# A change to a kernel

A Trainium2 kernel in raw Bass. Each change is traced through the code before it is run; then its result is given, and at the end why.

## The inputs

From the reference program:

~~~python
kernel_name = 'mk_seq_preln_d4_jaxref_r8_07a5ff'
~~~

The reference program's inputs, by name, type and shape:

~~~text
L0_attn_x: float32 [16, 256, 128]
L0_attn_Wqkv: float32 [384, 128]
L0_attn_Wproj: float32 [128, 128]
L0_attn_bproj: float32 [128]
L0_ffn_w_gate: int32 [384, 128]
L0_ffn_w_up: int32 [384, 128]
L0_ffn_w_down: int32 [128, 384]
L1_attn_Wqkv: float32 [128, 384]
L1_attn_bqkv: float32 [384]
L1_attn_Wout: float32 [128, 128]
L1_attn_bout: float32 [128]
L1_ffn_router_w: float32 [16, 128]
L1_ffn_correction_bias: float32 [16]
L1_ffn_gate_w: float32 [16, 128, 32]
L1_ffn_up_w: float32 [16, 128, 32]
L1_ffn_down_w: float32 [16, 32, 128]
L1_ffn_shared_gate_w: float32 [256, 128]
L1_ffn_shared_up_w: float32 [256, 128]
L1_ffn_shared_down_w: float32 [128, 256]
L2_attn_in_proj_w: float32 [128, 128]
L2_attn_conv_w: float32 [128, 1, 4]
L2_attn_conv_b: float32 [128]
L2_attn_W_q: float32 [128, 128]
L2_attn_W_k: float32 [128, 128]
L2_attn_W_v: float32 [128, 128]
L2_attn_W_alpha: float32 [128, 128]
L2_attn_b_alpha: float32 [128]
L2_attn_W_beta: float32 [128, 128]
L2_attn_b_beta: float32 [128]
L2_attn_out_proj_w: float32 [128, 128]
L2_ffn_W1: float32 [512, 128]
L2_ffn_b1: float32 [512]
L2_ffn_W2: float32 [128, 512]
L2_ffn_b2: float32 [128]
L3_attn_Wr: float32 [128, 2]
L3_attn_br: float32 [2]
L3_attn_step_bias: float32 [3]
L3_attn_ln1_g: float32 [128]
L3_attn_ln1_b: float32 [128]
L3_attn_ln2_g: float32 [128]
L3_attn_ln2_b: float32 [128]
L3_attn_ls1: float32 [128]
L3_attn_ls2: float32 [128]
L3_attn_Wqkv: float32 [128, 384]
L3_attn_Wout: float32 [128, 128]
L3_attn_Wgate: float32 [128, 128]
L3_attn_Win_ssm: float32 [128, 256]
L3_attn_conv_w: float32 [128, 1, 4]
L3_attn_conv_b: float32 [128]
L3_attn_Wout_ssm: float32 [128, 128]
L3_attn_Wg: float32 [128, 8]
L3_attn_W1: float32 [8, 128, 256]
L3_attn_W2: float32 [8, 256, 128]
L3_attn_W3: float32 [8, 128, 256]
L3_ffn_router_kernel_DE: float32 [128, 8]
L3_ffn_kernel_gating_EDF: float32 [8, 128, 256]
L3_ffn_kernel_up_EDF: float32 [8, 128, 256]
L3_ffn_kernel_down_EFD: float32 [8, 256, 128]
~~~

## The kernel

This version passes the check below. Parts that the changes do not touch are left out, as marked.

~~~python
from contextlib import ExitStack
import numpy as np
import concourse.bass as bass
from concourse import mybir
F32 = mybir.dt.float32
F32R = mybir.dt.float32r
BF16 = mybir.dt.bfloat16
I32 = mybir.dt.int32
ALU = mybir.AluOpType
ACT = mybir.ActivationFunctionType
AX = mybir.AxisListType
P = 128
BATCH, T, C = 16, 256, 128
TILES = BATCH * T // P
BLK = 512
NBLK = BATCH * T // BLK
H, HD = 16, 8
LN_EPS = 1e-5
BIG = 1e30
# ... lines 20 to 31 stand in the diff
    "const": [("ident", 128), ("low", 128), ("upinc", 128), ("gt", 128), ("lvl", 7 * 128), ("bd8", 128), ("bd64", 128),
              ("isl", 2), ("code16", 16), ("code4", 4), ("sel16", 512)],
    "maskc": [("i100", 128), ("mnat", 512)],
}
INTS = 3 * 384
PRIMED = ("kept", "logits_ready", "logits_read", "five_read")
class Signal:
    def __init__(self, sem, per, base):
        self.sem, self.per, self.base = sem, per, base
    def at(self, it, k=None):
        return self.base + it * self.per + (self.per if k is None else k)
# ... lines 43 to 53 left out
class Kernel:
    def __init__(self, nc, ctx, dram):
        self.nc, self.ctx, self.dram = nc, ctx, dram
        self.nsem = 0
        self.events = {}
        self.phases = []
        self.ps = ctx.enter_context(nc.psum_tensor("ps", [P, 8, 512], F32))
        self.X = self.sb("X", [P, TILES, C])
# ... lines 62 to 70 stand in the diff
        at = 4096
        for name in ("l0", "l1a", "l1f"):
            self.alloc_pack(name, self.region[:, at:at + width[name]])
            at += width[name]
# ... lines 75 to 77 left out
        self.alloc_pack("l3m", self.scr2[:, 0:width["l3m"]])
        self.alloc_pack("l3f", self.region[:, 4096:4096 + width["l3f"]])
        self.mpack = self.sb("w_mask", [P, 640], BF16)
        self.neghalf = self.sb("neghalf", [P, 64])
        self.stats = self.sb("stats", [P, 4, 6])
        self.mv = self.sb("mv", [P, 4, 2])
        self.vare = self.sb("vare", [P, 4])
        self.rstd = self.sb("rstd", [P, 4])
        self.xn = self.sb("xn", [P, 4, C])
        self.logits = self.sb("logits", [P, TILES, 16])
        self.combine = self.sb("combine", [P, TILES, 16])
# ... lines 89 to 92 left out
        self.ready = {n: self.sem("weights_ready_" + n) for n in ("l1a", "l3a")}
        self.phase_end = self.sem("phase_end")
    def sb(self, name, shape, dt=F32):
        return self.ctx.enter_context(self.nc.sbuf_tensor(name, shape, dt))
# ... lines 97 to 99 left out
    def signals(self, blocks, **per):
        found = {}
        for name, n in per.items():
            if name not in self.events:
                self.events[name] = [self.sem(name), 1 if name in PRIMED else 0]
            sem, base = self.events[name]
            found[name] = Signal(sem, n, base)
# ... lines 107 to 109 left out
        at, views = 0, {}
# ... lines 111 to 115 left out
    def carve(self, *shapes, base=None):
        out, at = [], 0
        base = self.scr if base is None else base
        for s in shapes:
            n = int(np.prod(s))
            v = base[:, at:at + n]
            if len(s) == 2:
                v = v.rearrange("p (a b) -> p a b", b=s[1])
            elif len(s) == 3:
                v = v.rearrange("p (a b c) -> p a b c", b=s[1], c=s[2])
            elif len(s) == 4:
# ... lines 127 to 132 stand in the diff
        pool.tensor_tensor(self.neghalf[:, 62:63], self.neghalf[:, 60:61], self.neghalf[:, 61:62], ALU.add)
        pool.drain()
    def add_phase(self, **engines):
        self.phases.append(engines)
# ... lines 137 to 143 left out
def bc(ap, shape):
    return ap.broadcast_to(shape)
class Norm:
    def __init__(self, k, tiles, bank, router=None, tail_t=None, scale=None, shift=None, src=None):
        self.k, self.J, self.bank, self.router, self.tail_t = k, tiles, bank, router, tail_t
        self.scale, self.shift, self.src = scale, shift, src
# ... lines 150 to 176 left out
    def pool(self, pool, it):
# ... lines 178 to 183 left out
        if self.router is not None:
            pool.wait_ge(self.e["xt_ready"].sem, self.e["xt_ready"].at(it))
            k.step(pool)
            pool.tensor_copy(k.XT[:, bass.ts(it, self.J * P)], self.tail_t).then_inc(self.e["kept"].sem, 1)
# ... lines 188 to 205 left out
    def act(self, act, it):
# ... lines 207 to 217 left out
        if self.scale is None:
            act.activation(dst, src, ACT.Copy).then_inc(self.e["xt_ready"].sem, 1)
        else:
            act.activation(dst, src, ACT.Identity, bias=self.shift, scale=self.scale).then_inc(self.e["xt_ready"].sem, 1)
# ... lines 222 to 228 left out
def phase_setup(k):
    nc = k.nc
    ln = Norm(k, 4, 0)
    def sp(sp):
        for name in ("const", "l0"):
            sp.dma_start(k.wload[name], k.dram[name]).then_inc(k.arrive[name], 16)
        sp.dma_start(k.X[:, :, :], k.dram["x"]).then_inc(k.arrive["x"], 16)
# ... lines 236 to 259 left out
    k.add_phase(sp=sp, pool=pool, dve=dve, act=act, pe=pe)
def phase_linear_attention(k):
    nc, ps, w, cst = k.nc, k.ps, k.w["l0"], k.w["const"]
    e = k.signals(NBLK, xs_ready=1, q_ready=1, kv_ready=1, neg_ready=2, exp_ready=2, phi_ready=1, v_ready=1,
# ... lines 264 to 270 stand in the diff
        return ap.rearrange("p (b t) c -> p b t c", b=2)
    def pool(pool):
        pool.memset(vb[:, :, 128:129], 1.0)
        def body(it):
# ... lines 275 to 277 left out
            pool.tensor_copy(xs, k.XT[:, bass.ts(it, BLK)]).then_inc(e["xs_ready"].sem, 1)
            ln.pool(pool, it)
        over(pool, NBLK, body)
    def pe(pe):
        pe.wait_ge(k.arrive["l0"], 16)
        def body(it, late):
            if begun(it):
                pe.wait_ge(e["phi_ready"].sem, e["phi_ready"].at(it - 1))
            pe.matmul(ps[:, 0, :], w["wq"], k.XT[:, bass.ts(it, BLK)], start=True, stop=True).then_inc(e["q_ready"].sem, 1)
# ... lines 287 to 307 left out
            if begun(it):
                pe.wait_ge(e["proj_read"].sem, e["proj_read"].at(it - 1))
            for j in range(4):
                ins = pe.matmul(ps[:, 6, j * P:(j + 1) * P], oT[:, j * P:(j + 1) * P], w["wproj"], start=True, stop=True)
            ins.then_inc(e["proj_ready"].sem, 1)
        over_late(pe, NBLK, body, lambda it: ln.pe(pe, it))
    def act(act):
        def body(it, late):
# ... lines 316 to 323 left out
            act.activation(vb[:, :, 0:128].rearrange("p (b t) c -> p b t c", b=2), kpart(128),
                           ACT.Copy).then_inc(e["v_ready"].sem, 1)
        over_late(act, NBLK, body, lambda it: ln.act(act, it))
    def dve(dve):
        dve.wait_ge(k.arrive["l0"], 16)
        def body(it):
# ... lines 330 to 352 left out
            if begun(it):
                dve.wait_ge(e["proj_ready"].sem, e["proj_ready"].at(it - 1))
            dve.tensor_tensor(oT, ps[:, 4, :], rden, ALU.mult).then_inc(e["norm_ready"].sem, 1)
            dve.wait_ge(e["proj_ready"].sem, e["proj_ready"].at(it))
            dve.tensor_tensor(tmp, ps[:, 6, :].rearrange("p (j c) -> p j c", c=P),
                              w["bproj"].rearrange("p (a c) -> p a c", a=1).broadcast_to([P, 4, P]),
                              ALU.add).then_inc(e["proj_read"].sem, 1)
# ... lines 360 to 366 left out
def phase_ffn(k, w, chunks, per_y, func=ACT.Silu, b1=None, comb_t=None, routed=0, comb=None, finish=None, ln=None,
              pre=None, store=None):
    nc, ps = k.nc, k.ps
# ... lines 370 to 374 left out
    sil, hT, acc, hu, tmp = k.carve((2, 512), (2, 512), (4, 128), (512,), (4, 128))
    gate, up, down = w
    def pe(pe):
        if pre:
            pre(pe)
        def gu(it, c):
# ... lines 381 to 397 left out
            if c < routed:
                pe.matmul(ps[:, 6, :], k.w["const"]["sel16"][0:16, c * P:(c + 1) * P],
                          comb_t[0:16, bass.ts(it, BLK)], start=True, stop=True).then_inc(e["spread"].sem, 1)
# ... lines 401 to 423 left out
        def late(it):
            if ln:
                ln.pe(pe, it)
                if ln.router is not None:
                    ln.pe_route(pe, it)
# ... lines 429 to 452 left out
        def late(it):
            if ln:
                ln.act(act, it)
                if ln.router is not None:
                    ln.act_route(act, it)
        over_late(act, NBLK, body, late)
    def dve(dve):
        def body(it):
# ... lines 461 to 471 left out
            for c in range(chunks):
                if gated:
# ... lines 474 to 480 left out
                    if c < routed:
                        dve.tensor_tensor(hu, ps[:, s, :], sil[:, c % 2, :], ALU.mult)
                        dve.drain()
                        dve.wait_ge(e["spread"].sem, e["spread"].at(it, c + 1))
# ... lines 485 to 525 left out
def spread_last(ap, m):
    return ap.rearrange("p (n a) -> p n a", a=1).broadcast_to([P, ap.shape[1], m])
def phase_route_groups(k, comb_t):
    nc, ps, cst, w = k.nc, k.ps, k.w["const"], k.w["l1f"]
    e = k.signals(1, bounded=1, score_exp=1, combined=1)
    t = k.signals(NBLK, staged=1, comb_turned=1, comb_kept=1)
    expn, score, sb, eq, picked, sel, top, gs, g1, g2, geq, stage = k.carve(
        (32, 16), (32, 16), (32, 16), (32, 16), (32, 16), (32, 16), (256,), (32, 4), (32, 4), (32, 4), (32, 4), (4, 16))
    def act(act):
        act.wait_ge(e["bounded"].sem, e["bounded"].at(0))
        act.activation(expn, expn, ACT.Exp, scale=-1.0).then_inc(e["score_exp"].sem, 1)
        def body(it):
            act.wait_ge(t["comb_turned"].sem, t["comb_turned"].at(it))
            act.activation(comb_t[0:16, bass.ts(it, BLK)], ps[0:16, 0, :], ACT.Copy).then_inc(t["comb_kept"].sem, 1)
# ... lines 540 to 550 left out
    def pool(pool):
        pool.wait_ge(e["combined"].sem, e["combined"].at(0))
        def body(it):
# ... lines 554 to 556 left out
            pool.tensor_copy(stage, k.combine[:, bass.ts(it, 4), :]).then_inc(t["staged"].sem, 1)
        over(pool, NBLK, body)
    def dve(dve):
        dve.wait_ge(k.arrive["l1f"], 16)
# ... lines 561 to 601 left out
def phase_route_two(k, renormalise):
    cst = k.w["const"]
# ... lines 604 to 614 left out
    def dve(dve):
        dve.tensor_reduce(top[:, 0:TILES], k.logits[:, :, 0:8], AX.X, ALU.max)
        dve.drain()
        dve.tensor_tensor(v, k.logits[:, :, 0:8], spread_last(top[:, 0:TILES], 8),
                          ALU.subtract).then_inc(e["shifted"].sem, 1)
# ... lines 620 to 631 left out
        if soft:
            dve.tensor_reduce(pair[:, 1, :], v, AX.X, ALU.max)
            dve.drain()
            dve.tensor_tensor(pair[:, 0, :], pair[:, 1, :], pair[:, 0, :], ALU.subtract).then_inc(s["gap_ready"].sem, 1)
# ... lines 636 to 648 left out
        else:
# ... lines 650 to 653 left out
            dve.tensor_reduce(top[:, 0:TILES], sel, AX.X, ALU.add)
# ... lines 655 to 657 left out
            dve.reciprocal(top[:, TILES:2 * TILES], top[:, 0:TILES])
            dve.drain()
            dve.tensor_tensor(k.combine[:, :, 0:8], sel, spread_last(top[:, TILES:2 * TILES], 8), ALU.mult)
    k.add_phase(act=act, dve=dve)
def over_staged(eng, n, body, late, stages):
    body(0, lambda stage: None)
    with eng.Fori(1, n) as it:
        body(it, lambda stage: late(it - 1, stage))
    for stage in range(stages):
        late(n - 1, stage)
# ... lines 668 to 681 stand in the diff
        return ps[:, n // 2, (n % 2) * 256:(n % 2) * 256 + 256]
# ... lines 683 to 688 stand in the diff
            pool.drain()
            pool.tensor_scalar(bm[:, 0:4], w["bq"], cst["isl"][:, 0:1], None, ALU.mult)
            pool.tensor_scalar(bm[:, 4:8], w["bk"], cst["isl"][:, 1:2], None, ALU.mult)
        else:
            pool.memset(bm, 0.0)
        pool.drain().then_inc(k.ready[name], 1)
        def body(it, late):
            if begun(it):
                pool.wait_ge(e["proj_in"].sem, e["proj_in"].at(it - 1))
            k.step(pool)
            pool.tensor_copy(xs, k.XT[:, bass.ts(it, 256)]).then_inc(e["xs_ready"].sem, 1)
            late(0)
        over_staged(pool, BATCH, body, lambda it, stage: ln.pool(pool, it), 1)
    def pe(pe):
        pe.wait_ge(k.ready[name], 1)
        pe.wait_ge(k.arrive["mask"], 16)
        pe.wait_ge(k.arrive["l1f"], 16)
        def scores(it, u):
            g, b = u // 2, 2 * (u % 2)
            for qt in range(2):
                for a in range(2):
                    r = slice(64 * (u % 2) + 32 * a, 64 * (u % 2) + 32 * a + 32)
                    ins = pe.matmul(ps[:, b + a, qt * 256:(qt + 1) * 256], qa[r, g, qt * P:(qt + 1) * P], ka[r, g, :],
                                    start=True, stop=not causal)
                if causal:
                    for a in range(2):
                        ins = pe.matmul(ps[:, b + a, qt * 256:(qt + 1) * 256], i100, mnat[:, qt * 256:(qt + 1) * 256],
                                        start=False, stop=True)
            ins.then_inc(e["nat_ready"].sem, 1)
        def turn(it, h):
            u, a = h // 2, h % 2
            if h >= 2:
                pe.wait_ge(e["low_ready"].sem, e["low_ready"].at(it, h - 1))
            for kt in range(2):
                for qt in range(2):
                    at = kt * 256 + qt * P
                    ins = pe.transpose(ps[:, 4 + a, at:at + P], Pn[:, u % 2, a, qt * 256 + kt * P:qt * 256 + (kt + 1) * P],
# ... lines 726 to 740 stand in the diff
            if begun(it):
                pe.wait_ge(e["prob_ready"].sem, e["prob_ready"].at(it - 1, 7))
            for n in range(8):
                if n == 4 and begun(it):
                    pe.wait_ge(e["prob_ready"].sem, e["prob_ready"].at(it - 1))
                wn = (w["wq"] if n % 2 == 0 else w["wk"])[:, (n // 2) * P:(n // 2 + 1) * P]
                ins = pe.matmul(proj(n), wn, x, start=True, stop=True)
                if n % 2:
                    ins.then_inc(e["proj_in"].sem, 1)
            late(0)
            pe.wait_ge(e["xs_ready"].sem, e["xs_ready"].at(it))
            for t in range(2):
                ins = pe.matmul(values_ps[:, t * P:(t + 1) * P], xs[:, t * P:(t + 1) * P], w["wv"], start=True,
                                stop=not biased)
                if biased:
                    ins = pe.matmul(values_ps[:, t * P:(t + 1) * P], cst["upinc"][0:1, :], w["bv"][0:1, :], start=False,
                                    stop=True)
            ins.then_inc(e["proj_in"].sem, 1)
            pe.wait_ge(e["split_ready"].sem, e["split_ready"].at(it, 2))
            scores(it, 0)
            pe.wait_ge(e["split_ready"].sem, e["split_ready"].at(it, 4))
            scores(it, 1)
            late(1)
            for u in range(8):
                pe.wait_ge(e["prob_ready"].sem, e["prob_ready"].at(it, u + 1))
                if u < 6:
                    scores(it, u + 2)
                if u == 0:
                    pe.wait_ge(e["split_ready"].sem, e["split_ready"].at(it))
                for h in (2 * u, 2 * u + 1):
# ... lines 771 to 781 stand in the diff
                values(it, 14)
# ... lines 783 to 797 stand in the diff
                ln.pe(pe, it)
            if stage == 4:
                ln.pe_route(pe, it)
        over_staged(pe, BATCH, body, late, 5)
    def act(act):
        act.wait_ge(k.ready[name], 1)
        def exponentials(it, h):
# ... lines 805 to 807 left out
            if u >= 2:
                act.wait_ge(e["prob_turned"].sem, e["prob_turned"].at(it, h - 3))
            for qt in range(2):
                ins = act.activation(Pn[:, u % 2, a, qt * 256:(qt + 1) * 256],
                                     ps[:, 2 * (u % 2) + a, qt * 256:(qt + 1) * 256], ACT.Exp,
                                     bias=nf[:, u % 2, qt, a:a + 1], accum_out=sums[:, qt, h:h + 1])
            if a == 1:
                ins.then_inc(e["prob_ready"].sem, 1)
        def body(it, late):
            for n in range(8):
                if n % 2 == 0:
                    act.wait_ge(e["proj_in"].sem, e["proj_in"].at(it, n // 2 + 1))
                    if n >= 4:
                        act.wait_ge(e["split_ready"].sem, e["split_ready"].at(it, n // 2 - 1))
                side = 4 * (n % 2) + n // 2
                act.activation(th[:, n % 4, :], proj(n), ACT.Identity, bias=bm[:, side:side + 1],
                               scale=cst["isl"][:, n % 2:n % 2 + 1]).then_inc(e["half_ready"].sem, 1)
# ... lines 825 to 832 stand in the diff
            exponentials(it, 1)
            for h in range(H):
                if h < H - 2:
                    exponentials(it, h + 2)
# ... lines 837 to 845 stand in the diff
                if h == 15:
# ... lines 847 to 854 stand in the diff
                ln.act_route(act, it)
        over_staged(act, BATCH, body, late, 3)
    def dve(dve):
        dve.wait_ge(k.ready[name], 1)
        def maxima(it, u):
            dve.wait_ge(e["nat_ready"].sem, e["nat_ready"].at(it, u + 1))
            b = 2 * (u % 2)
            dve.tensor_reduce(nf[:, u % 2].rearrange("p q a -> p a q"),
                              ps[:, b:b + 2, :].rearrange("p a (q s) -> p a q s", q=2), AX.X, ALU.max,
                              negate=True).then_inc(e["max_ready"].sem, 1)
        def body(it, late):
            late(0)
            for n in range(8):
                dve.wait_ge(e["half_ready"].sem, e["half_ready"].at(it, (n | 1) + 1))
                dst = (ka if n % 2 else qa)[:, n // 2, :]
                b = zero[:, 0:1] if not biased else (w["bk"] if n % 2 else w["bq"])[:, n // 2:n // 2 + 1]
                ins = dve.scalar_tensor_tensor(dst, proj(n), b, th[:, n % 4, :].bitcast(F32), ALU.add, ALU.subtract)
# ... lines 872 to 879 stand in the diff
            for u in range(8):
                if u < 6:
# ... lines 882 to 888 stand in the diff
                if u == 4:
                    late(3)
# ... lines 891 to 903 stand in the diff
                ln.stats(dve, it)
            if stage == 3:
                ln.normalise(dve, it)
        over_staged(dve, BATCH, body, late, 4)
    k.add_phase(pool=pool, pe=pe, act=act, dve=dve)
def conv_taps(dve, c, x, cw, cb):
    dve.tensor_scalar(c, x, cw[:, 3:4], cb, ALU.mult, ALU.add)
    for n in range(1, 4):
        dve.drain()
        dve.scalar_tensor_tensor(c[:, :, n:T], x[:, :, 0:T - n], cw[:, 3 - n:4 - n], c[:, :, n:T], ALU.mult, ALU.add)
# ... lines 914 to 916 left out
def phase_delta_inputs(k, qkv, alpha, beta):
    nc, ps, w = k.nc, k.ps, k.w["l2a"]
    e = k.signals(NBLK, xp_ready=1, conv_ready=1, conv_gate=1, xc_ready=1, five_ready=1, gates_ready=1,
                  gates_kept=1, squares=1, norms_ready=1, inverse_norms=1, five_read=1)
    c, sg, xc, gz, sq, n2, rn, ab = k.carve(
# ... lines 922 to 945 left out
        def late(it):
            act.wait_ge(e["five_ready"].sem, e["five_ready"].at(it))
            act.activation(sq, ps[:, 1:5, 0:256], ACT.Square).then_inc(e["squares"].sem, 1)
            act.wait_ge(e["gates_ready"].sem, e["gates_ready"].at(it))
            act.activation(gz, gz, ACT.Sigmoid).then_inc(e["gates_kept"].sem, 1)
# ... lines 951 to 961 left out
            conv_taps(dve, two(c), two(ps[:, 0, :]), w["cw"], w["cb"])
# ... lines 963 to 967 left out
        def late(it):
            dve.wait_ge(e["five_ready"].sem, e["five_ready"].at(it))
            dve.tensor_tensor(gz[:, 1], tiles4(ps[:, 5, :]), row4(w["bb"]), ALU.add)
            dve.wait_ge(e["squares"].sem, e["squares"].at(it))
            dve.tensor_tensor(gz[:, 0], ps[:, 1:5, 384:512], row4(w["ba"]), ALU.add).then_inc(e["gates_ready"].sem, 1)
            dve.tensor_reduce(n2.rearrange("p a b -> p (a b)"), sq.rearrange("p a (b d) -> p (a b) d", d=64), AX.X, ALU.add)
            dve.drain()
            dve.tensor_scalar(n2, n2, 1e-24, None, ALU.max).then_inc(e["norms_ready"].sem, 1)
            dve.wait_ge(e["gates_kept"].sem, e["gates_kept"].at(it))
            dve.tensor_reduce(ab, gz.rearrange("p a j (h d) -> p (a j h) d", d=64), AX.X, ALU.add)
            dve.drain()
            dve.tensor_scalar(alpha[:, bass.ts(it, 4), :], ab[:, 0:8].rearrange("p (j h) -> p j h", h=2), 1.0 / 64, None,
                              ALU.mult)
            dve.tensor_scalar(beta[:, bass.ts(it, 4), :], ab[:, 8:16].rearrange("p (j h) -> p j h", h=2), 1.0 / 64, None,
                              ALU.mult)
            dve.tensor_scalar(ab[:, 8:16], ab[:, 8:16], 1.0 / 64, None, ALU.mult)
            dve.drain()
            dve.wait_ge(e["inverse_norms"].sem, e["inverse_norms"].at(it))
            for j in range(4):
                t = it * 4 + j
                dve.tensor_tensor(qkv[:, t, 0:256].rearrange("p (b d) -> p b d", d=64),
                                  ps[:, 1 + j, 0:256].rearrange("p (b d) -> p b d", d=64), spread_last(rn[:, j, :], 64),
                                  ALU.mult)
                ins = dve.tensor_tensor(qkv[:, t, 256:384].rearrange("p (b d) -> p b d", d=64),
                                        ps[:, 1 + j, 256:384].rearrange("p (b d) -> p b d", d=64),
                                        spread_last(ab[:, 8 + 2 * j:10 + 2 * j], 64), ALU.mult)
            ins.then_inc(e["five_read"].sem, 1)
            dve.drain()
        over_late(dve, NBLK, body, late)
    k.add_phase(pe=pe, act=act, pool=pool, dve=dve)
def phase_decays(k, alpha, la, gam):
    ps, cst = k.ps, k.w["const"]
# ... lines 1000 to 1007 left out
    def pe(pe):
# ... lines 1009 to 1011 left out
        pe.matmul(ps[:, 0, 64:128], cst["gt"], flat, start=True, stop=True).then_inc(e["log_sums"].sem, 1)
    k.add_phase(dve=dve, act=act, pe=pe)
def phase_delta_rule(k, qkv, beta, la, gam):
    nc, ps, cst, w = k.nc, k.ps, k.w["const"], k.w["l2a"]
# ... lines 1016 to 1024 left out
    at = [0]
# ... lines 1026 to 1036 left out
    U, S, R, QS, O, oT, tmp = more(4, 128), more(2, 128), more(2, 128), more(2, 128), more(4, 128), more(512,), more(4, 128)
    bv, wk = nat[:, :, 3, :], None
# ... lines 1039 to 1044 left out
    def pool(pool):
        def body(it):
# ... lines 1047 to 1067 left out
            pool.tensor_tensor(ratio, ratio, row4(cst["upinc"], 8), ALU.mult).then_inc(e["ratio_ready"].sem, 1)
            ln.pool(pool, it)
        over(pool, NBLK, body)
    def pe(pe):
        def body(it, late):
            pe.wait_ge(e["copied"].sem, e["copied"].at(it))
            if begun(it):
                pe.wait_ge(e["proj_read"].sem, e["proj_read"].at(it - 1))
# ... lines 1076 to 1144 left out
            pe.wait_ge(e["oT_kept"].sem, e["oT_kept"].at(it))
            for t in range(4):
                ins = pe.matmul(ps[:, 6, t * P:(t + 1) * P], oT[:, t * P:(t + 1) * P], w["wout"], start=True, stop=True)
            ins.then_inc(e["proj_ready"].sem, 1)
        over_late(pe, NBLK, body, lambda it: ln.pe(pe, it))
    def act(act):
        def body(it, late):
            act.wait_ge(e["qk_turned"].sem, e["qk_turned"].at(it))
            act.activation(kqT.rearrange("p t n c -> p t (n c)"), ps[:, 0:4, 0:384], ACT.Copy).then_inc(e["qk_kept"].sem, 1)
# ... lines 1154 to 1160 left out
            act.activation(U.rearrange("p (b c) d -> p c b d", c=2)[:, 0], tiles4(ps[:, 0, 0:256]),
                           ACT.Copy).then_inc(e["u0_kept"].sem, 1)
            act.wait_ge(e["u1_ready"].sem, e["u1_ready"].at(it))
            act.activation(U.rearrange("p (b c) d -> p c b d", c=2)[:, 1], tiles4(ps[:, 3, 0:256]),
                           ACT.Copy).then_inc(e["u1_kept"].sem, 1)
            act.wait_ge(e["o_turned"].sem, e["o_turned"].at(it))
            act.activation(oT, ps[:, 5, :], ACT.Copy).then_inc(e["oT_kept"].sem, 1)
        over_late(act, NBLK, body, lambda it: ln.act(act, it))
    def dve(dve):
        def body(it):
# ... lines 1171 to 1192 left out
                        dve.tensor_tensor(Xm[:, us, :], row4(cst["ident"]), T1[:, us, :], ALU.subtract)
                        ins = dve.tensor_tensor(XTm[:, us, :], row4(cst["ident"]), tiles4(ps[:, 3 * hf + 2, :]), ALU.subtract)
# ... lines 1195 to 1201 left out
            dve.tensor_tensor(S, tiles4(ps[:, 1, 0:256]), row4(cst["bd64"], 2), ALU.mult).then_inc(e["s_kept"].sem, 1)
# ... lines 1203 to 1210 left out
            dve.tensor_tensor(R, bv.rearrange("p (b c) d -> p c b d", c=2)[:, 1], R, ALU.subtract).then_inc(e["rhs_ready"].sem, 1)
# ... lines 1212 to 1217 left out
            dve.wait_ge(e["proj_ready"].sem, e["proj_ready"].at(it))
            xb = k.X[:, bass.ts(it, 4), :]
            dve.tensor_tensor(xb, xb, tiles4(ps[:, 6, :]), ALU.add)
            dve.drain().then_inc(e["proj_read"].sem, 1)
# ... lines 1222 to 1224 left out
def phase_ternary(k, names):
    ps, cst, w = k.ps, k.w["const"], k.w["l2f"]
# ... lines 1227 to 1256 left out
def phase_mix_inputs(k, xp, ssm, gate, wsum, rest):
    nc, ps, w, cst = k.nc, k.ps, k.w["l3a"], k.w["const"]
    e = k.signals(NBLK, xs_ready=1, xz_ready=1, nat_in=1, z_gate=1, g_gate=1, r_biased=1, r_kept=1,
                  conv_ready=1, conv_gate=1, ssm_in=1, ssm_out=1, ssm_read=1, gg_used=1)
    xs, c, sg, zg, u, gg, r, al, hl, tm = k.carve(
        (512,), (512,), (512,), (512,), (512,), (4, 128), (4, 4), (4, 1), (3, 4), (4, 4))
    def pool(pool):
        def body(it):
# ... lines 1265 to 1267 left out
            pool.tensor_copy(xs, k.XT[:, bass.ts(it, BLK)]).then_inc(e["xs_ready"].sem, 1)
# ... lines 1269 to 1283 left out
        def late(it):
            pe.wait_ge(e["ssm_in"].sem, e["ssm_in"].at(it))
            for j in range(4):
                ins = pe.matmul(ps[:, 4, j * P:(j + 1) * P], u[:, j * P:(j + 1) * P], w["wssm"], start=True, stop=True)
            ins.then_inc(e["ssm_out"].sem, 1)
# ... lines 1289 to 1305 left out
            conv_taps(dve, two(c), two(ps[:, 0, :]), w["cw"], w["cb"])
# ... lines 1307 to 1311 left out
            dve.tensor_tensor(r[:, :, 1:4], tm[:, :, 1:2].broadcast_to([P, 4, 3]), row4(w["sb"]), ALU.add)
# ... lines 1313 to 1338 left out
        def late(it):
            dve.wait_ge(e["ssm_out"].sem, e["ssm_out"].at(it))
            for j in range(4):
                ins = dve.tensor_scalar(ssm[:, it * 4 + j, :], ps[:, 4, j * P:(j + 1) * P],
                                        rest[:, bass.ds(it * 4 + j, 1)], None, ALU.mult)
            ins.then_inc(e["ssm_read"].sem, 1)
        over_late(dve, NBLK, body, late)
    k.add_phase(pe=pe, act=act, pool=pool, dve=dve)
def eight_layers(nc, dram):
    with ExitStack() as ctx:
        k = Kernel(nc, ctx, dram)
        region = lambda at, n: k.region[:, at:at + n * TILES].rearrange("p (t c) -> p t c", t=TILES)
        X = k.X
        phase_setup(k)
        phase_linear_attention(k)
        def add_y(bias=None):
            def finish(dve, it, acc, tmp, e):
                y = tiles4(k.ps[:, 4, :])
                xb = X[:, bass.ts(it, 4), :]
                if bias is None:
                    dve.tensor_tensor(xb, xb, y, ALU.add)
                else:
                    dve.tensor_tensor(tmp, y, row4(bias), ALU.add)
                    dve.drain()
                    dve.tensor_tensor(xb, xb, tmp, ALU.add)
# ... lines 1364 to 1366 left out
        phase_ffn(k, (w[:, 0:384], w[:, 384:768], w[:, 768:1152]), 3, 3, finish=add_y(), ln=Norm(k, 4, 7))
        def add_attention(dve, it, y, tmp, e):
            dve.tensor_tensor(tmp, y, row4(k.w["l1a"]["bout"], 2), ALU.add).then_inc(e["proj_read"].sem, 1)
            dve.drain()
# ... lines 1371 to 1379 stand in the diff
        phase_ffn(k, (w["gate"], w["up"], w["down"]), 6, 6, routed=4, comb_t=comb_t, finish=add_y(), ln=Norm(k, 4, 7))
        qkv = region(0, 384)
        heads = lambda at: k.small[:, at:at + 64].rearrange("p (t h) -> p t h", h=2)
# ... lines 1383 to 1397 left out
        def blend(dve, it, y, tmp, e):
            tl = bass.ts(it, 2)
            dve.tensor_tensor(tmp, y, gate[:, tl, :], ALU.mult).then_inc(e["proj_read"].sem, 1)
            dve.drain()
            dve.tensor_tensor(tmp, tmp, ssm[:, tl, :], ALU.add)
            dve.drain()
            dve.tensor_tensor(tmp, tmp, row4(w["ls1"], 2), ALU.mult)
            dve.drain()
# ... lines 1406 to 1412 stand in the diff
            dve.tensor_tensor(acc, acc, row4(w["ls2"]), ALU.mult)
            dve.drain()
            dve.tensor_tensor(acc, acc, xp[:, bass.ts(it, 4), :], ALU.add)
            dve.drain()
            for j in range(4):
                dve.scalar_tensor_tensor(X[:, it * 4 + j, :], acc[:, j, :], k.small[:, bass.ds(320 + it * 4 + j, 1)],
                                         X[:, it * 4 + j, :], ALU.mult, ALU.add)
# ... lines 1420 to 1427 left out
        tail4 = k.scr2[:, 8192:8704]
# ... lines 1429 to 1436 left out
        def store(e):
            def sp(sp):
                def body(it):
                    sp.wait_ge(e["rows_done"].sem, e["rows_done"].at(it))
                    sp.dma_start(dram["out"][:, bass.ts(it, 4), :], X[:, bass.ts(it, 4), :]).then_inc(k.stored, 16)
# ... lines 1442 to 1499 left out
def rows(a):
    return np.broadcast_to(np.asarray(a).reshape(1, -1), (P, np.asarray(a).size))
def chunked(w):
    n = w.shape[0] // P
    return w.reshape(n, P, w.shape[1]).transpose(1, 0, 2).reshape(P, -1)
def heads_four(w):
    m = w.reshape(w.shape[0], 4, 4, 1, HD)
# ... lines 1507 to 1512 stand in the diff
    c = {"ident": i == j, "low": i >= j, "upinc": i <= j, "gt": i > j}
    c["lvl"] = np.concatenate([(i // (2 * n) == j // (2 * n)) & (i % (2 * n) >= n) & (j % (2 * n) < n)
                               for n in (1, 2, 4, 8, 16, 32, 64)], 1)
    c["bd8"] = i // 8 == j // 8
    c["bd64"] = i // 64 == j // 64
    c["isl"] = np.stack([(np.arange(P) % 32) // 8 >= 2, ((np.arange(P) % 32) // 8) % 2 == 1], 1)
    c["code16"] = rows(16 - np.arange(16))
    c["code4"] = rows(4 - np.arange(4))
    e = np.arange(P)[:, None]
    c["sel16"] = (e < 16) & (e == np.arange(512)[None, :] // 32)
    out = np.concatenate([np.asarray(c[n], f) for n, _ in PACK["const"]], 1)
    q, s = np.arange(P)[:, None], np.arange(T)[None, :]
    m = [np.where(i == j, 100.0, 0.0)]
    m += [np.where(s > q + P * t, -100.0, 0.0) for t in range(2)]
    return out, np.concatenate(m, 1).astype(np.float32)
def layout(x):
    a = {n: np.asarray(v) for n, v in x.items()}
    g = lambda n: a[n]
    w = {}
    qkv = g("L0_attn_Wqkv").T
# ... lines 1533 to 1539 stand in the diff
                    gate=np.concatenate([flat(g("L1_ffn_gate_w")), g("L1_ffn_shared_gate_w").T], 1),
                    up=np.concatenate([flat(g("L1_ffn_up_w")), g("L1_ffn_shared_up_w").T], 1),
                    down=np.concatenate([chunked(g("L1_ffn_down_w").reshape(512, P)),
                                         chunked(g("L1_ffn_shared_down_w").T)], 1))
    w["l2a"] = dict(win=g("L2_attn_in_proj_w").T, cw=g("L2_attn_conv_w").reshape(P, 4),
                    cb=g("L2_attn_conv_b").reshape(P, 1),
                    w5=np.concatenate([g("L2_attn_W_" + n).T for n in ("q", "k", "v", "alpha", "beta")], 1),
                    ba=rows(g("L2_attn_b_alpha")), bb=rows(g("L2_attn_b_beta")), wout=g("L2_attn_out_proj_w").T)
    w["l2f"] = dict(w1=g("L2_ffn_W1").T, w2=chunked(g("L2_ffn_W2").T), b1=g("L2_ffn_b1").reshape(4, P).T,
                    b2=rows(g("L2_ffn_b2")))
    n = "L3_attn_"
    qkv = g(n + "Wqkv")
    w["l3a"] = dict(wr=g(n + "Wr"), br=rows(g(n + "br")), sb=rows(g(n + "step_bias")),
                    g1=g(n + "ln1_g").reshape(P, 1), be1=g(n + "ln1_b").reshape(P, 1),
# ... lines 1554 to 1560 stand in the diff
    w["l3f"] = dict(router=g("L3_ffn_router_kernel_DE"), gate=flat(g("L3_ffn_kernel_gating_EDF")),
                    up=flat(g("L3_ffn_kernel_up_EDF")), down=chunked(g("L3_ffn_kernel_down_EFD").reshape(2048, P)))
    out = {name: np.ascontiguousarray(np.concatenate([d[n] for n, _ in PACK[name]], 1)) for name, d in w.items()}
    out["wint"] = np.ascontiguousarray(np.concatenate([g("L0_ffn_w_gate").T, g("L0_ffn_w_up").T,
                                                       chunked(g("L0_ffn_w_down").T)], 1))
    out["x"] = np.ascontiguousarray(g("L0_attn_x").reshape(TILES, P, C).transpose(1, 0, 2))
    out["const"], out["mask"] = constants()
    return out
def kernel(**inputs):
# ... lines 1570 to 1577 left out
    dram["out"] = nc.dram_tensor("out", (P, TILES, C), F32, kind="ExternalOutput").ap()
# ... lines 1579 to 1582 left out
~~~

## The check

Each version is built for the chip and then run in the instruction-level simulator with its race detector on. The run must end, and the outputs must be finite and agree with the reference within bounds. A version can fail by a data race, a semaphore race, a deadlock, NaN or inf, wrong values, a read of memory that it has not written, or a refusal by the build. The simulator fills memory that was never written with NaN and refuses most reads of bytes that still belong to an earlier tile.

## Change 1, to the kernel above

~~~diff
--- before.py
+++ after.py
@@ -20,12 +20,12 @@
 EXP_MIN = -85.0
 PACK = {
     "l0": [("wq", 128), ("wkv", 256), ("wproj", 128), ("bproj", 128)],
-    "l1a": [("wq", 512), ("wk", 512), ("wv", 128), ("wout", 128), ("bq", 4), ("bk", 4), ("bv", 128), ("bout", 128)],
+    "l1a": [("wq", 512), ("wk", 512), ("wv", 128), ("wout", 256), ("bq", 4), ("bk", 4), ("bv", 128), ("bout", 128)],
     "l1f": [("router", 16), ("bias", 16), ("gate", 768), ("up", 768), ("down", 768)],
     "l2a": [("win", 128), ("cw", 4), ("cb", 1), ("w5", 640), ("ba", 128), ("bb", 128), ("wout", 128)],
     "l2f": [("w1", 512), ("w2", 512), ("b1", 4), ("b2", 128)],
     "l3a": [("wr", 2), ("br", 2), ("sb", 3), ("g1", 1), ("be1", 1), ("g2", 1), ("be2", 1), ("ls1", 128), ("ls2", 128),
-            ("wq", 512), ("wk", 512), ("wv", 128), ("wout", 128), ("wgate", 128), ("win", 256), ("cw", 4), ("cb", 1),
+            ("wq", 512), ("wk", 512), ("wv", 128), ("wout", 256), ("wgate", 128), ("win", 256), ("cw", 4), ("cb", 1),
             ("wssm", 128), ("wg", 8)],
     "l3m": [("gate", 2048), ("up", 2048), ("down", 2048)],
     "l3f": [("router", 8), ("gate", 2048), ("up", 2048), ("down", 2048)],
@@ -62,9 +62,9 @@
         self.XT = self.sb("XT", [P, TILES * P])
         self.w, self.wload = {}, {}
         self.region = self.sb("region", [P, TILES * 384])
-        self.scr = self.sb("scr", [P, 5888])
+        self.scr = self.sb("scr", [P, 4992])
         self.scr2 = self.sb("scr2", [P, 9728])
-        self.scr_r = self.sb("scr_r", [P, 7680], F32R)
+        self.scr_r = self.sb("scr_r", [P, 8704], F32R)
         width = {n: sum(c for _, c in PACK[n]) for n in PACK}
         for name in ("const", "l2a", "l2f", "l3a"):
             self.alloc_pack(name, self.sb("w_" + name, [P, width[name]])[:, :])
@@ -127,6 +127,7 @@
                 v = v.rearrange("p (a b c d) -> p a b c d", b=s[1], c=s[2], d=s[3])
             out.append(v)
             at += n
+        print('CARVE', at)
         assert at <= base.shape[1], (at, base.shape)
         return out
     def step(self, pool):
@@ -264,7 +265,8 @@
                   prod_ready=1, bd_ready=1, out_ready=1, norm_ready=1, proj_ready=1, proj_read=1)
     ln = Norm(k, 4, 7)
     xs, qneg, kneg, phq, phk, vb, bd, ksb, rden, oT, tmp = k.carve(
-        (512,), (512,), (4, 128), (512,), (4, 128), (4, 129), (2, 128), (2, 128), (512,), (512,), (4, 128))
+        (512,), (512,), (4, 128), (512,), (4, 128), (4, 129), (2, 128), (2, 128), (512,), (512,), (4, 128),
+        base=k.scr2)
     def kpart(lo):
         return ps[:, 1:3, :].rearrange("p b (t c) -> p b t c", c=256)[:, :, :, lo:lo + 128]
     def four(ap):
@@ -668,14 +670,16 @@
 def phase_attention(k, name, w, biased, causal, finish, ln):
     nc, ps, cst = k.nc, k.ps, k.w["const"]
     e = k.signals(BATCH, xs_ready=1, proj_in=5, half_ready=9, split_ready=5, nat_ready=8, max_ready=8, prob_ready=8,
-                  prob_turned=16, high_ready=16, low_ready=16, av_done=16, rden_ready=1, heads_ready=1, heads_turned=1,
-                  oT_kept=1, proj_ready=1, proj_read=1)
-    xs, O, both, rden, sums, oT, nf, bm, tmp, zero = k.carve(
-        (256,), (2, 128), (2 * H, HD), (2 * H,), (2, H), (256,), (2, 2, 2), (8,), (2, 128), (8,),
-        base=k.scr)
+                  prob_turned=16, high_ready=16, low_ready=16, av_done=16, rden_ready=1, rden_turned=1, rden_kept=1,
+                  heads_ready=1, proj_ready=1, proj_read=1)
+    xs, oT, rden, spread, rT, sums, nf, bm, tmp, zero = k.carve(
+        (256,), (512,), (2 * H,), (2 * H, 2 * HD), (512,), (2, H), (2, 2, 2), (8,), (2, 128), (8,), base=k.scr)
     Pn, = k.carve((2, 2, 512), base=k.scr2[:, 6144:8192])
-    qa, ka, th, V, Pt = k.carve((4, 256), (4, 256), (4, 256), (2, H, 2 * HD), (2, 2, 1024), base=k.scr_r)
-    Pt = Pt.rearrange("p b s (a c) -> p b s a c", a=2)
+    qa, ka, V, slots = k.carve((4, 256), (4, 256), (2, 2, 8 * 144), (2, 2, 512), base=k.scr_r)
+    Pt = [slots[:, n] for n in range(2)]
+    th = Pt[0].rearrange("p s (a c) -> p (s a) c", a=2)
+    vh = V.rearrange("p t g (i c) -> p t g i c", c=144)
+    vsrc = ps[:, 5, 0:256].rearrange("p (t g i d) -> p t g i d", t=2, g=2, d=HD)
     i100, mnat = k.mpack[:, 0:128], k.mpack[:, 128:640]
     values_ps = ps[:, 5, 0:256]
     def proj(n):
@@ -683,6 +687,7 @@
     def pool(pool):
         pool.wait_ge(k.arrive[name], 16)
         pool.memset(zero, 0.0)
+        pool.memset(V.bitcast(F32), 0.0)
         pool.tensor_scalar(w["wq"], w["wq"], float(HD) ** -0.5, None, ALU.mult)
         if biased:
             pool.tensor_scalar(w["bq"], w["bq"], float(HD) ** -0.5, None, ALU.mult)
@@ -726,15 +731,13 @@
                                        cst["ident"])
             ins.then_inc(e["prob_turned"].sem, 1)
         def values(it, h):
-            u, a = h // 2, h % 2
             pe.wait_ge(e["low_ready"].sem, e["low_ready"].at(it, h + 1))
-            for qt in range(2):
+            g, i = h // 8, h % 8
+            for kt in range(2):
                 for s in range(2):
-                    for kt in range(2):
-                        at = kt * 256 + qt * P
-                        ins = pe.matmul(ps[:, 6, (qt * H + h) * 16:(qt * H + h + 1) * 16],
-                                        Pt[:, u % 2, s, a, at:at + P], V[:, kt, h, :],
-                                        start=(s == 0 and kt == 0), stop=(s == 1 and kt == 1))
+                    ins = pe.matmul(ps[:, 6, g * 256:(g + 1) * 256], V[:, kt, g, P * i:P * (i + 1)],
+                                    Pt[h % 2][:, s, kt * 256:(kt + 1) * 256],
+                                    start=(i == 0 and kt == 0 and s == 0), stop=(i == 7 and kt == 1 and s == 1))
             ins.then_inc(e["av_done"].sem, 1)
         def body(it, late):
             x = k.XT[:, bass.ts(it, 256)]
@@ -771,11 +774,11 @@
                     turn(it, h)
                     if u:
                         values(it, h - 2)
-                if u == 1:
+                if u == 0:
                     late(2)
-                if u == 4:
+                if u == 3:
                     late(3)
-                if u == 6:
+                if u == 5:
                     late(4)
         def late(it, stage):
             if stage == 0:
@@ -783,15 +786,19 @@
                 values(it, 15)
             if stage == 1:
                 pe.wait_ge(ln.e["logits_read"].sem, ln.e["logits_read"].at(it - 1))
+                pe.wait_ge(e["rden_ready"].sem, e["rden_ready"].at(it))
+                for g in range(2):
+                    for t in range(2):
+                        ins = pe.transpose(ps[:, 7, g * 256 + t * P:g * 256 + (t + 1) * P],
+                                           spread[:, t * H + 8 * g:t * H + 8 * g + 8, :].rearrange("p a b -> p (a b)"),
+                                           cst["ident"])
+                ins.then_inc(e["rden_turned"].sem, 1)
+            if stage == 2:
                 pe.wait_ge(e["heads_ready"].sem, e["heads_ready"].at(it))
                 for t in range(2):
-                    ins = pe.transpose(ps[:, 7, t * P:(t + 1) * P], O[:, t, :], cst["ident"])
-                ins.then_inc(e["heads_turned"].sem, 1)
-            if stage == 2:
-                pe.wait_ge(e["oT_kept"].sem, e["oT_kept"].at(it))
-                for t in range(2):
-                    ins = pe.matmul(ps[:, 7, 256 + t * P:256 + (t + 1) * P], oT[:, t * P:(t + 1) * P], w["wout"],
-                                    start=True, stop=True)
+                    for g in range(2):
+                        ins = pe.matmul(ps[:, 7, 256 + t * P:256 + (t + 1) * P], oT[:, g * 256 + t * P:g * 256 + (t + 1) * P],
+                                        w["wout"][:, g * P:(g + 1) * P], start=(g == 0), stop=(g == 1))
                 ins.then_inc(e["proj_ready"].sem, 1)
             if stage == 3:
                 pe.wait_ge(e["proj_read"].sem, e["proj_read"].at(it))
@@ -825,8 +832,9 @@
             act.wait_ge(e["proj_in"].sem, e["proj_in"].at(it))
             if begun(it):
                 act.wait_ge(e["av_done"].sem, e["av_done"].at(it - 1))
-            act.activation(V[:, :, :, 0:HD], values_ps.rearrange("p (t h d) -> p t h d", t=2, d=HD),
-                           ACT.Copy).then_inc(e["half_ready"].sem, 1)
+            for t in range(2):
+                ins = act.activation(vh[:, t, :, :, 0:HD], vsrc[:, t], ACT.Copy)
+            ins.then_inc(e["half_ready"].sem, 1)
             if begun(it):
                 act.wait_ge(e["rden_ready"].sem, e["rden_ready"].at(it - 1))
             exponentials(it, 0)
@@ -837,9 +845,9 @@
                 if h == 1:
                     late(0)
                 act.wait_ge(e["prob_turned"].sem, e["prob_turned"].at(it, h + 1))
-                if h >= 4:
-                    act.wait_ge(e["av_done"].sem, e["av_done"].at(it, h - 3))
-                act.activation(Pt[:, h // 2 % 2, 0, h % 2, :], ps[:, 4 + h % 2, :], ACT.Copy).then_inc(
+                if h >= 2:
+                    act.wait_ge(e["av_done"].sem, e["av_done"].at(it, h - 1))
+                act.activation(Pt[h % 2][:, 0, :], ps[:, 4 + h % 2, :], ACT.Copy).then_inc(
                     e["high_ready"].sem, 1)
                 if h == 11:
                     late(1)
@@ -847,8 +855,8 @@
                     late(2)
         def late(it, stage):
             if stage == 0:
-                act.wait_ge(e["heads_turned"].sem, e["heads_turned"].at(it))
-                act.activation(oT, ps[:, 7, 0:256], ACT.Copy).then_inc(e["oT_kept"].sem, 1)
+                act.wait_ge(e["rden_turned"].sem, e["rden_turned"].at(it))
+                act.activation(rT, ps[:, 7, :], ACT.Copy).then_inc(e["rden_kept"].sem, 1)
             if stage == 1:
                 ln.act(act, it)
             if stage == 2:
@@ -872,8 +880,10 @@
                 if n % 2:
                     ins.then_inc(e["split_ready"].sem, 1)
             dve.wait_ge(e["half_ready"].sem, e["half_ready"].at(it))
-            dve.tensor_tensor(V[:, :, :, HD:2 * HD], values_ps.rearrange("p (t h d) -> p t h d", t=2, d=HD),
-                              V[:, :, :, 0:HD].bitcast(F32), ALU.subtract).then_inc(e["split_ready"].sem, 1)
+            for t in range(2):
+                ins = dve.tensor_tensor(vh[:, t, :, :, HD:2 * HD], vsrc[:, t], vh[:, t, :, :, 0:HD].bitcast(F32),
+                                        ALU.subtract)
+            ins.then_inc(e["split_ready"].sem, 1)
             maxima(it, 0)
             late(1)
             maxima(it, 1)
@@ -882,7 +892,8 @@
                     maxima(it, u + 2)
                 for a in range(2):
                     dve.wait_ge(e["high_ready"].sem, e["high_ready"].at(it, 2 * u + a + 1))
-                    dve.tensor_tensor(Pt[:, u % 2, 1, a, :], ps[:, 4 + a, :], Pt[:, u % 2, 0, a, :].bitcast(F32),
+                    h = 2 * u + a
+                    dve.tensor_tensor(Pt[h % 2][:, 1, :], ps[:, 4 + a, :], Pt[h % 2][:, 0, :].bitcast(F32),
                                       ALU.subtract).then_inc(e["low_ready"].sem, 1)
                 if u == 2:
                     late(2)
@@ -891,13 +902,13 @@
         def late(it, stage):
             if stage == 0:
                 dve.wait_ge(e["prob_ready"].sem, e["prob_ready"].at(it))
-                dve.reciprocal(rden, sums.rearrange("p t h -> p (t h)")).then_inc(e["rden_ready"].sem, 1)
+                dve.reciprocal(rden, sums.rearrange("p t h -> p (t h)"))
+                dve.drain()
+                dve.tensor_copy(spread, spread_last(rden, 2 * HD)).then_inc(e["rden_ready"].sem, 1)
             if stage == 1:
                 dve.wait_ge(e["av_done"].sem, e["av_done"].at(it))
-                dve.tensor_reduce(both, ps[:, 6, :].rearrange("p (h s d) -> p h d s", s=2, d=HD), AX.X, ALU.add)
-                dve.drain()
-                dve.tensor_tensor(O.rearrange("p t (h d) -> p (t h) d", d=HD), both, spread_last(rden, HD),
-                                  ALU.mult).then_inc(e["heads_ready"].sem, 1)
+                dve.wait_ge(e["rden_kept"].sem, e["rden_kept"].at(it))
+                dve.tensor_tensor(oT, ps[:, 6, :], rT, ALU.mult).then_inc(e["heads_ready"].sem, 1)
             if stage == 2:
                 dve.wait_ge(e["proj_ready"].sem, e["proj_ready"].at(it))
                 finish(dve, it, ps[:, 7, 256:512].rearrange("p (t c) -> p t c", c=P), tmp, e)
@@ -1371,9 +1382,9 @@
             xb = X[:, bass.ts(it, 2), :]
             dve.tensor_tensor(xb, xb, tmp, ALU.add)
             dve.drain()
-        tail_t = k.sb("tail_t", [P, 256])
+        tail_t = k.scr2[:, 8704:8960]
         phase_attention(k, "l1a", k.w["l1a"], True, True, add_attention,
-                        Norm(k, 2, 7, router=k.w["l1f"]["router"], tail_t=tail_t[:, :]))
+                        Norm(k, 2, 7, router=k.w["l1f"]["router"], tail_t=tail_t))
         comb_t = k.region[:, 0:TILES * P]
         phase_route_groups(k, comb_t)
         w = k.w["l1f"]
@@ -1406,7 +1417,7 @@
             dve.tensor_tensor(xp[:, tl, :], xp[:, tl, :], tmp, ALU.add)
             dve.drain()
         phase_attention(k, "l3a", w, False, False, blend,
-                        Norm(k, 2, 7, router=w["wg"], tail_t=tail_t[:, :], scale=w["g2"], shift=w["be2"],
+                        Norm(k, 2, 7, router=w["wg"], tail_t=tail_t, scale=w["g2"], shift=w["be2"],
                              src=lambda t: xp[:, t, :]))
         phase_route_two(k, "sum")
         def halted(dve, it, acc, tmp, e):
@@ -1507,6 +1518,9 @@
     return np.broadcast_to(m, (w.shape[0], 4, 4, 4, HD)).reshape(w.shape[0], 512)
 def heads_four_bias(b):
     return np.broadcast_to(b.reshape(4, 4, 1, HD), (4, 4, 4, HD)).reshape(4, P).T
+def heads_halves(w):
+    m = w.reshape(H, 1, HD, C)
+    return chunked(np.broadcast_to(m, (H, 2, HD, C)).reshape(2 * C, C))
 def constants():
     f = np.float32
     i, j = np.arange(P)[:, None], np.arange(P)[None, :]
@@ -1533,7 +1547,7 @@
     w["l0"] = dict(wq=qkv[:, 0:128], wkv=qkv[:, 128:384], wproj=g("L0_attn_Wproj").T, bproj=rows(g("L0_attn_bproj")))
     qkv, b = g("L1_attn_Wqkv"), g("L1_attn_bqkv")
     w["l1a"] = dict(wq=heads_four(qkv[:, 0:128]), wk=heads_four(qkv[:, 128:256]), wv=qkv[:, 256:384],
-                    wout=g("L1_attn_Wout"), bq=heads_four_bias(b[0:128]), bk=heads_four_bias(b[128:256]),
+                    wout=heads_halves(g("L1_attn_Wout")), bq=heads_four_bias(b[0:128]), bk=heads_four_bias(b[128:256]),
                     bv=rows(b[256:384]), bout=rows(g("L1_attn_bout")))
     flat = lambda m: m.transpose(1, 0, 2).reshape(P, -1)
     w["l1f"] = dict(router=g("L1_ffn_router_w").T, bias=rows(g("L1_ffn_correction_bias")),
@@ -1554,7 +1568,7 @@
                     g2=g(n + "ln2_g").reshape(P, 1), be2=g(n + "ln2_b").reshape(P, 1),
                     ls1=rows(g(n + "ls1")), ls2=rows(g(n + "ls2")),
                     wq=heads_four(qkv[:, 0:128]), wk=heads_four(qkv[:, 128:256]), wv=qkv[:, 256:384],
-                    wout=g(n + "Wout"), wgate=g(n + "Wgate"), win=g(n + "Win_ssm"),
+                    wout=heads_halves(g(n + "Wout")), wgate=g(n + "Wgate"), win=g(n + "Win_ssm"),
                     cw=g(n + "conv_w").reshape(P, 4), cb=g(n + "conv_b").reshape(P, 1), wssm=g(n + "Wout_ssm"),
                     wg=g(n + "Wg"))
     w["l3m"] = dict(gate=flat(g(n + "W1")), up=flat(g(n + "W3")), down=chunked(g(n + "W2").reshape(2048, P)))
~~~

### Trace

1. Hunks in order.
- PACK: `wout` 128 to 256 columns in `l1a` and `l3a`.
- Kernel buffers: `scr` 5888 to 4992, `scr_r` 7680 to 8704.
- `carve` prints its total.
- `phase_linear_attention` carves from `scr2`.
- Attention setup: `O`, `both` go; `spread`, `rT`, a 512-wide `oT` arrive. `V` becomes padded `(2, 2, 1152)`; `Pt` is two slots by `h % 2`; `th` becomes a view of `Pt[0]`. Signals `rden_turned`, `rden_kept` replace `heads_turned`, `oT_kept`.
- Pool: memset of `V`.
- PE `values`: output turned, bank 6, accumulated over eight heads; `late(2..4)` one trip earlier; `late` stages 1 and 2 rewritten, bank 7.
- ACT: `V` high parts in two instructions, `av_done` wait at `h - 1`, stage 0 copies `rT`.
- DVE: `V` low parts, `Pt` low parts by slot, stage 0 builds `spread`, stage 1 waits `rden_kept` and multiplies bank 6.
- `tail_t` moves into `scr2[:, 8704:8960]`.
- Host: `heads_halves` repeats each head's `wout` rows for the high and low halves.

2. Space. Per-partition column changes: `scr` -896, `scr_r` +1024, `w_l3a` +128, `tail_t` -256, sum 0. `l1a` becomes 512+512+128+256+4+4+128+128 = 1672; with `l0` 640 and `l1f` 2336 from 4096 it ends at 8744 of 12288. Attention's `scr` carve is 256+512+32+512+512+32+8+8+256+8 = 2136. Its `scr_r` carve is 1024+1024+4608+2048 = 8704, exact. Linear attention needs 5124, above 4992, but `scr2` has 9728. `phase_route_groups` takes 3904. The bases of the delta-rule carves are left out, so nothing rests on them.

3. `tail_t` at 8704:8960. In attention `Pn` occupies 6144:8192 of `scr2`, `l3m` 0:6144 and `tail4` 8192:8704. No overlap among these four.

4. Does the padded `V` give each head its rows? Head i starts at 144i; window `P * i` starts at 128i, so the head sits at 16i..16i+15 inside it. For i = 7: 1008..1023 in 896..1023. Head i-1 ends at 144i-129, below 128i for i under 9; head i+1 starts at 144i+144, past the window. Everything else is zero from `pool.memset(V.bitcast(F32), 0.0)`, published by `pool.drain().then_inc(k.ready[name], 1)`, for which PE, ACT and DVE wait. Rows 16i+8s+d match `heads_halves`.

5. Accumulation in bank 6. The start is at h = 0 for columns 0:256 and at h = 8 for 256:512. By the Trainium skill's PSUM page the second start clears bits of the whole bank, not data. Group 0 stopped at h = 7 and adds nothing later, so its sums stay. Are they overwritten by the next batch before DVE reads them? `values(it, 0)` is issued at u = 1, and `late(2)` at u = 0 waits `heads_ready`, raised by the DVE read. Closed.

6. `Pt` slots inside a batch. ACT writes `Pt[h % 2][:, 0]` after `av_done` at `h - 1`, which means values 0 to h-2 are complete; h-2 is the slot's last user. Closed for h = 2 to 15.

7. `th` over `Pt[0]`. `th = Pt[0].rearrange("p s (a c) -> p (s a) c", a=2)` puts `th[:, 0]`, `th[:, 1]` on the high half and `th[:, 2]`, `th[:, 3]` on the low half of slot 0. Who still reads slot 0 when the next batch starts? `values(it, 14)` uses `Pt[14 % 2]`, that is slot 0, and it sits in PE's `late` stage 0.
PE in body(1): waits `prob_ready` of batch 0, issues n = 0 and 1 and increments `proj_in` to 6 (5 per batch, plus 1), continues to n = 7, and only then runs `late(0)`, which is `values(0, 14)` and `values(0, 15)`.
ACT in body(1): `act.wait_ge(e["proj_in"].sem, e["proj_in"].at(it, n // 2 + 1))` with n = 0 passes at 6, then `act.activation(th[:, n % 4, :], ...)` writes the first 256 columns of `Pt[0][:, 0]`.

8. Is there another wait that holds ACT? Its last slot wait in batch 0, at h = 15, is `av_done` at 14, covering values 0 to 13; value 14 is the fifteenth increment. The wait `av_done.at(it - 1)` stands after the n loop, just before the `V` write. In the loop, n = 0 to 3 need only `proj_in`; n >= 4 adds `split_ready`. None depends on `values(0, 14)`.

9. Is PE held the other way? `values(0, 14)` waits `low_ready` at (0, 15), a DVE increment from batch 0, which does not cover ACT's new `th` write. So the ACT write and PE read of the same SBUF bytes are unordered. ACT can start after two projections while PE has six more. In the kernel before the change `th` had its own columns in `scr_r`, so this pair did not exist.

10. Following the new `rden_kept` wait. DVE in body(1): `maxima(it, 0)`, `late(1)`, `maxima(it, 1)`. Stage 1 waits `rden_kept` of batch 0. ACT raises it in `late(0)` at h = 1, after `exponentials(it, 2)` and `exponentials(it, 3)`. These read `nf[:, 1]`, produced by `maxima(it, 1)`, behind DVE's blocked wait. The lines of `exponentials` that would hold the `max_ready` wait are left out; if that wait is there for head 2, ACT, DVE and then PE (at `heads_ready`) stand still for ever. If it is not there, the `nf` read is itself unordered. This point lies later in body(1) than step 7.

11. `spread` and `rT`. DVE drains between reciprocal and `tensor_copy(spread, ...)`, and PE waits `rden_ready`. PE's transposes fill bank 7, ACT copies it after `rden_turned`, and `wout` results go to columns 256:512 only after `heads_ready`, which follows `rden_kept`. Closed as to data.

12. Ranking. Layout, sums and slot rotation hold. Two faults appear in the second batch of the first attention phase. The `th`/`Pt[0]` overlap is met at the start of that batch, rests only on printed lines and exists on every schedule. The wait cycle through `rden_kept` follows later and rests partly on left-out lines. The forecast is a data race between ACT's `th` write and PE's read in `values(0, 14)`, with the deadlock as the main alternative.

Verdict before the run: it fails with a data race (chance of passing: 3 in 100).

### Result

The version failed with a data race.

~~~text
RaceCondition: Single-core race (core 0)
WRITE(scr_r) without proper synchronization with prior op READ(scr_r) which is PE instruction #581, but this WRITE is only synchronized with PE instructions through #574.
Prior Instruction I-592 :  PE Matmult wait:S[low_ready]>=R[PE_tmp_589] out=[dt.float32@ps_set+3328:[[4096, 128], [1, 256]]] in=[dt.float32r@scr_r_set+6656:[[8704, 128], [1, 256]], dt.float32r@scr_r_set+3968:[[8704, 128], [1, 128]]] start_tensor_calc=False stop_tensor_calc=False tile_size=(128, 128) tile_position=(0, 0) 
Current Instruction I-3453 : ACT Activation wait:S[proj_in]>=R[Activation_tmp_3450] out=[dt.float32r@scr_r_set+6656:[[8704, 128], [1, 256]]] in=[dt.float32@ps_set:[[4096, 128], [1, 256]], dt.float32@scr_set+1864:[[4992, 128], [1, 1]], dt.float32@w_const_set+1664:[[2198, 128], [1, 1]], 0] func=ActivationFunctionType.Identity  update:S[half_ready]++1
~~~

## Trying a fix

Step 7: ACT I-3453 writes `th` over `Pt[0]` (scr_r column 6656) while PE #581, in `values(0, 14)`, is ordered only through #574. ACT must await `av_done` first. Step 10's `rden_kept` cycle, and a likely one from `late(3)` at `u == 3` awaiting DVE's at `u == 4`, need mending too.

~~~diff
--- before.py
+++ after.py
@@ -777,5 +777,5 @@
                 if u == 0:
                     late(2)
-                if u == 3:
+                if u == 4:
                     late(3)
                 if u == 5:
@@ -822,4 +822,6 @@
                 ins.then_inc(e["prob_ready"].sem, 1)
         def body(it, late):
+            if begun(it):
+                act.wait_ge(e["av_done"].sem, e["av_done"].at(it - 1))
             for n in range(8):
                 if n % 2 == 0:
@@ -831,6 +833,4 @@
                                scale=cst["isl"][:, n % 2:n % 2 + 1]).then_inc(e["half_ready"].sem, 1)
             act.wait_ge(e["proj_in"].sem, e["proj_in"].at(it))
-            if begun(it):
-                act.wait_ge(e["av_done"].sem, e["av_done"].at(it - 1))
             for t in range(2):
                 ins = act.activation(vh[:, t, :, :, 0:HD], vsrc[:, t], ACT.Copy)
@@ -886,6 +886,6 @@
             ins.then_inc(e["split_ready"].sem, 1)
             maxima(it, 0)
+            maxima(it, 1)
             late(1)
-            maxima(it, 1)
             for u in range(8):
                 if u < 6:
~~~

The earlier `av_done` wait covers `values(it - 1, 14)` and `values(it - 1, 15)`, and PE reaches both without new ACT work. `maxima(it, 1)` now precedes the `rden_kept` wait, so head 2 can proceed. PE's `late(3)` again follows heads 8 and 9, which DVE needs before normalising. No space or count changes. The remaining risk is an ordering in left-out Norm lines, chiefly around `late(4)` at `u == 5`; passing is likelier than not. Chance of passing: 80 in 100.

The patched version passed the check.

The run confirms the three moves together, not on a chip; none was tested alone. The patch cures the race, but gives up the overlap of ACT's first `th` write with the old batch's last values, and PE's earlier `late(3)`. "ACT must await `av_done` first" is too strong: PE could issue `values(it, 14)` before the next `proj_in`. `av_done` at 15 would cover `th`. The `late(3)` cycle guesses at left-out Norm lines.

## Why change 1 failed

The message bears out the rule: a wait on a PE increment covers PE work only up to and including the instruction that carries the counted increment. A deferred late stage is issued after the next batch's first `proj_in`, so that wait cannot cover it. In the kernel before the change, `th` had its own columns.

A chip would be harmed too: nothing keeps ACT from overwriting head 14's probabilities before PE reads them. Not run.

The trace in hindsight. The forecast was right. Step 7 decided it, with steps 8 and 9 finding no covering wait.

Step 10 rested partly on left-out lines of `exponentials`; no run settles it, since the race came first and the patched version runs `maxima(it, 1)` before DVE's `late(1)`.

The trace used PE's `late(2)` at u = 0 in steps 5 and 10, but never asked whether the moves of `late(3)` and `late(4)` could block. With PE's `late(3)` at u = 3 and DVE's `late(3)` at u = 4, `ln.pe` likely waits for a normalise that stands behind `high_ready` of head 8, whose turn PE has not issued. The `ln.pe` lines are left out; the patched version puts PE's stage back at u = 4, and no run tested that move alone.

To carry over. When a scratch buffer becomes a view of a rotating slot, find the slot's last reader, including any deferred into the next iteration's late stage, and check that a wait at or before the first new writer counts an increment carried by that reader or ordered after it.
